# Rearranged loads and scheduling in the cross-attention and MoE kernel: transpose banks, score order, and an output tail split into three parts

A Trainium2 kernel in raw Bass, reviewed for correctness before it was run.

## The reference

~~~python
import numpy as np
import jax
import jax.numpy as jnp
def _softmax(x, axis=-1):
    return jax.nn.softmax(x, axis=axis)
def _gelu(x):
    return jax.nn.gelu(x, approximate=True)
def _silu(x):
    return jax.nn.silu(x)
def _sigmoid(x):
    return jax.nn.sigmoid(x)
def _layernorm(x, axis=-1, eps=1e-05):
    m = jnp.mean(x, axis=axis, keepdims=True)
    v = jnp.var(x, axis=axis, keepdims=True)
    return (x - m) / jnp.sqrt(v + eps)
def _scatter_add(tgt, idx, src, axis=0):
    return tgt.at[idx].add(src)
def _segment_sum(src, seg, n):
    return jax.ops.segment_sum(src, seg, n)
kernel_name = 'mk_xattn_ffn_d1_seqx_r8_110481'
def setup_inputs(seed: int=0):
    np.random.seed(seed)
    _w = jnp.asarray
    def _rec_inputs():
        import jax
        import jax.numpy as jnp
        _rk = jax.random.key(seed)
        x = -0.0005207 + 1.001 * jax.random.normal(jax.random.fold_in(_rk, 1), (2, 512, 128), jnp.float32)
        _lenS = 512 - jax.random.randint(jax.random.fold_in(_rk, 7), (2,), 0, max(1, 512 // 4) + 1, jnp.int32)
        _lenS2 = 77 - jax.random.randint(jax.random.fold_in(_rk, 8), (2,), 0, max(1, 77 // 4) + 1, jnp.int32)
        _ctx_1024P = jax.random.normal(jax.random.fold_in(_rk, 11), (2, 16, 128), jnp.float32)
        _ctx_1024c = jax.random.dirichlet(jax.random.fold_in(_rk, 511), 0.3 * jnp.ones((16,), jnp.float32), (2, 77))
        _ctx_1024t = jnp.einsum('bsk,bkd->bsd', _ctx_1024c, _ctx_1024P)
        _ctx_1024t = _ctx_1024t * jax.lax.rsqrt(jnp.mean(jnp.square(_ctx_1024t)) + 1e-12) * 0.953939
        ctx_1024 = 4.13588e-05 + 0.999923 * (_ctx_1024t + 0.3 * jax.random.normal(jax.random.fold_in(_rk, 611), (2, 77, 128), jnp.float32))
        return (x, ctx_1024)
    x, ctx_1024 = _rec_inputs()
    def _L0_xattn_setup():
        import jax, jax.numpy as jnp
        import numpy as np
        DIM = 128
        DIM_CTX = 128
        DIM_HEAD = 64
        HEADS = 16
        INNER = DIM_HEAD * HEADS
        EPS = 1e-05
        def _split_heads(t):
            b, n, _ = t.shape
            return t.reshape(b, n, HEADS, DIM_HEAD).transpose(0, 2, 1, 3)
        key = jax.random.key(seed)
        ks = jax.random.split(key, 6)
        b, n, m = (2, 128, 512)
        x = jax.random.normal(ks[0], (b, n, DIM), dtype=jnp.float32)
        context = jax.random.normal(ks[1], (b, m, DIM_CTX), dtype=jnp.float32)
        W_q = jax.random.normal(ks[2], (DIM, INNER), dtype=jnp.float32) * DIM ** (-0.5)
        W_kv = jax.random.normal(ks[3], (DIM_CTX, 2 * INNER), dtype=jnp.float32) * DIM_CTX ** (-0.5)
        W_out = jax.random.normal(ks[4], (INNER, DIM), dtype=jnp.float32) * INNER ** (-0.5)
        ln_gamma = jnp.ones((DIM,), dtype=jnp.float32)
        ln_beta = jnp.zeros((DIM,), dtype=jnp.float32)
        return {'x': x, 'context': context, 'W_q': W_q, 'W_kv': W_kv, 'W_out': W_out, 'ln_gamma': ln_gamma, 'ln_beta': ln_beta}
    _L0_xattn_all = _L0_xattn_setup()
    _L0_xattn_in = {k: v for k, v in _L0_xattn_all.items() if k in ('W_q', 'W_kv', 'W_out', 'ln_gamma', 'ln_beta')}
    del _L0_xattn_all
    def _L0_ffn_setup():
        import jax, jax.numpy as jnp
        import numpy as np
        D_MODEL = 128
        D_FF = 512
        NUM_EXPERTS = 8
        TOP_K = 2
        key = jax.random.key(seed)
        ks = jax.random.split(key, 9)
        s = 0.02
        x = jax.random.normal(ks[0], (2, 256, D_MODEL), dtype=jnp.float32)
        Wg = jax.random.normal(ks[1], (D_MODEL, NUM_EXPERTS), dtype=jnp.float32) * s
        bg = jnp.zeros((NUM_EXPERTS,), dtype=jnp.float32)
        W1 = jax.random.normal(ks[2], (NUM_EXPERTS, D_MODEL, D_FF), dtype=jnp.float32) * s
        b1 = jnp.zeros((NUM_EXPERTS, D_FF), dtype=jnp.float32)
        W3 = jax.random.normal(ks[3], (NUM_EXPERTS, D_MODEL, D_FF), dtype=jnp.float32) * s
        b3 = jnp.zeros((NUM_EXPERTS, D_FF), dtype=jnp.float32)
        W2 = jax.random.normal(ks[4], (NUM_EXPERTS, D_FF, D_MODEL), dtype=jnp.float32) * s
        b2 = jnp.zeros((NUM_EXPERTS, D_MODEL), dtype=jnp.float32)
        return {'x': x, 'Wg': Wg, 'bg': bg, 'W1': W1, 'b1': b1, 'W3': W3, 'b3': b3, 'W2': W2, 'b2': b2}
    _L0_ffn_all = _L0_ffn_setup()
    _L0_ffn_in = {k: v for k, v in _L0_ffn_all.items() if k in ('Wg', 'bg', 'W1', 'b1', 'W3', 'b3', 'W2', 'b2')}
    del _L0_ffn_all
    return {'x': x, 'ctx_1024': ctx_1024, 'L0_xattn_W_q': _L0_xattn_in['W_q'], 'L0_xattn_W_kv': _L0_xattn_in['W_kv'], 'L0_xattn_W_out': _L0_xattn_in['W_out'], 'L0_xattn_ln_gamma': _L0_xattn_in['ln_gamma'], 'L0_xattn_ln_beta': _L0_xattn_in['ln_beta'], 'L0_ffn_Wg': _L0_ffn_in['Wg'], 'L0_ffn_bg': _L0_ffn_in['bg'], 'L0_ffn_W1': _L0_ffn_in['W1'], 'L0_ffn_b1': _L0_ffn_in['b1'], 'L0_ffn_W3': _L0_ffn_in['W3'], 'L0_ffn_b3': _L0_ffn_in['b3'], 'L0_ffn_W2': _L0_ffn_in['W2'], 'L0_ffn_b2': _L0_ffn_in['b2']}
def reference(x, ctx_1024, L0_xattn_W_q, L0_xattn_W_kv, L0_xattn_W_out, L0_xattn_ln_gamma, L0_xattn_ln_beta, L0_ffn_Wg, L0_ffn_bg, L0_ffn_W1, L0_ffn_b1, L0_ffn_W3, L0_ffn_b3, L0_ffn_W2, L0_ffn_b2):
    import jax
    import jax.numpy as jnp
    def _L0_xattn_ref(x, context, W_q, W_kv, W_out, ln_gamma, ln_beta):
        import jax, jax.numpy as jnp
        import numpy as np
        DIM = 128
        DIM_CTX = 128
        DIM_HEAD = 64
        HEADS = 16
        INNER = DIM_HEAD * HEADS
        EPS = 1e-05
        def _split_heads(t):
            b, n, _ = t.shape
            return t.reshape(b, n, HEADS, DIM_HEAD).transpose(0, 2, 1, 3)
        scale = DIM_HEAD ** (-0.5)
        mu = jnp.mean(x, axis=-1, keepdims=True)
        var = jnp.mean(jnp.square(x - mu), axis=-1, keepdims=True)
        xn = (x - mu) * jax.lax.rsqrt(var + EPS) * ln_gamma + ln_beta
        q = _split_heads(xn @ W_q) * scale
        kv = context @ W_kv
        k, v = jnp.split(kv, 2, axis=-1)
        k = _split_heads(k)
        v = _split_heads(v)
        sim = jnp.einsum('bhid,bhjd->bhij', q, k)
        attn = jax.nn.softmax(sim, axis=-1)
        out = jnp.einsum('bhij,bhjd->bhid', attn, v)
        b_, h_, n_, d_ = out.shape
        out = out.transpose(0, 2, 1, 3).reshape(b_, n_, h_ * d_)
        return out @ W_out
    def _L0_ffn_ref(x, Wg, bg, W1, b1, W3, b3, W2, b2):
        import jax, jax.numpy as jnp
        import numpy as np
        D_MODEL = 128
        D_FF = 512
        NUM_EXPERTS = 8
        TOP_K = 2
        logits = x @ Wg + bg
        probs = jax.nn.softmax(logits, axis=-1)
        top_v, top_i = jax.lax.top_k(probs, TOP_K)
        top_v = top_v / (top_v.sum(axis=-1, keepdims=True) + 1e-06)
        onehot = jax.nn.one_hot(top_i, NUM_EXPERTS, dtype=x.dtype)
        combine = jnp.einsum('bsk,bske->bse', top_v, onehot)
        out = jnp.zeros_like(x)
        for e in range(NUM_EXPERTS):
            h = jax.nn.silu(x @ W1[e] + b1[e]) * (x @ W3[e] + b3[e])
            out = out + combine[..., e:e + 1] * (h @ W2[e] + b2[e])
        return out
    x = x + _L0_xattn_ref(_layernorm(x, axis=-1), ctx_1024, L0_xattn_W_q, L0_xattn_W_kv, L0_xattn_W_out, L0_xattn_ln_gamma, L0_xattn_ln_beta)
    x = x + _L0_ffn_ref(_layernorm(x, axis=-1), L0_ffn_Wg, L0_ffn_bg, L0_ffn_W1, L0_ffn_b1, L0_ffn_W3, L0_ffn_b3, L0_ffn_W2, L0_ffn_b2)
    return x
_drawn_inputs = setup_inputs
def setup_inputs(seed=0):
    import zlib
    import numpy as np
    out = dict(_drawn_inputs(seed))
    spreads = {'L0_xattn_ln_gamma': (1.0, 0.2),
     'L0_xattn_ln_beta': (0.0, 0.285),
     'L0_ffn_bg': (0.0, 0.1),
     'L0_ffn_b1': (0.0, 0.8),
     'L0_ffn_b3': (0.0, 0.8),
     'L0_ffn_b2': (0.0, 0.517)}
    factors = {'L0_ffn_W1': 7.125, 'L0_ffn_W3': 7.068, 'L0_ffn_W2': 6.473}
    for name, (base, spread) in spreads.items():
        noise = np.random.default_rng([zlib.crc32(name.encode()), seed]).standard_normal(out[name].shape)
        drawn = base * np.exp(spread * noise) if base else spread * noise
        out[name] = jnp.asarray(drawn.astype(out[name].dtype))
    for name, factor in factors.items():
        out[name] = (out[name] * factor).astype(out[name].dtype)
    return out
~~~

## The kernel before

This version passed the check below.

Parts that the change does not touch are left out, as marked.

~~~python
from contextlib import ExitStack
import concourse.bass as bass
from concourse import mybir
F32 = mybir.dt.float32
F32R = mybir.dt.float32r
ALU = mybir.AluOpType
ACT = mybir.ActivationFunctionType
AX = mybir.AxisListType
P = 128
BANK = 512
EPS = 1e-5
HALF_ROOT = -0.5
E_BASE = 2.718281828459045
def build(nc, x, ctx_in, w_q, w_kv, w_out, gamma, beta, w_g, b_g, w_1, b_1, w_3, b_3, w_2, b_2, out):
    B, S, D = x.shape
    M = ctx_in.shape[1]
    INNER = w_q.shape[1]
    DH = 64
    H = INNER // DH
    PAIRS = H // 2
    E = w_1.shape[0]
    FF = w_1.shape[2]
    FC = FF // P
    T = B * S // P
    TB = S // P
    HM = H * M
    CH = -(-HM // P)
    N = B * S
    SCALE = DH ** -0.5
    assert D == P and TB * P == BANK and E == 8
    ctx = ExitStack()
    with ctx:
        def sb(name, shape, dt=F32):
            return ctx.enter_context(nc.sbuf_tensor(name, shape, dt))
        def sem(name):
            return ctx.enter_context(nc.semaphore(name))
        psum = ctx.enter_context(nc.psum_tensor("psum", [P, 8, BANK], F32))
# ... lines 38 to 47 left out
        VECS = 2 * E * FC + E + 2
# ... lines 49 to 69 left out
        NP_ = 4
# ... lines 71 to 90 left out
        comb_dram = nc.dram_tensor("comb_scratch", [E, N], F32, kind="Internal")
# ... lines 92 to 96 left out
        HB = 4
# ... lines 98 to 151 left out
        PER = BANK // (B * M)
# ... lines 153 to 163 left out
        PB = 8
# ... lines 165 to 167 left out
        VO_AT = [-1, -1]
        LEAD = 4
        LAG_T = 3
        ORDER = [(j // 2, j % 2) for j in range(2 * FC)]
        FIRST_ORDER = [(0, 0), (1, 0), (2, 0), (3, 0), (2, 1), (3, 1), (0, 1), (1, 1)]
        LAST_ORDER = [(0, 0), (0, 1), (1, 0), (1, 1), (2, 0), (3, 0), (2, 1), (3, 1)]
        assert FC == 4
        FIRST_SPLIT = [2, 0, 1, 3]
        SPLIT_AT = [3, 4, 5, 6]
# ... lines 177 to 180 left out
        def split_in(parts, tokens_part, e, c):
            if isinstance(e, int) and e == 0 and c < 2:
                return tokens_part[:, 3 * c:3 * c + 3, :]
            return parts[:, c, :, :]
        halves = [range(0, TB), range(TB, T)]
        norms = [halves[0], halves[0], halves[1], halves[1], halves[0], range(TB, T - 1), range(T - 1, T)]
        normed_by = [sum(len(g) for g in norms[:n + 1]) for n in range(len(norms))]
        vo_groups = [(b, range(i, min(i + 4, CH))) for b in range(B) for i in range(0, CH, 4)]
        stage = [("vT", i) for i in range(len(kv_groups))] + [("voT", i) for i in range(len(h_groups))]
        stage += [("xnT", 2)] + [("vo", i) for i, (b, _) in enumerate(vo_groups) if VO_AT[b] < 0]
        pt_groups = [range(i, min(i + 4, CH)) for i in range(0, CH, 4)]
        for t in range(T):
            stage += [("pT", t, i) for i in range(len(pt_groups))]
            stage += [("vo", i) for i, (b, _) in enumerate(vo_groups) if VO_AT[b] == t]
            stage += ([("logits", 0)] if t == T - 2 else []) + [("y", t)]
            if t == T - 3:
                stage += [("xfT", 0)]
        stage += [("xfT", 1), ("logits", 1), ("combT", 0), ("combT", 1)]
        slot = {key: n for n, key in enumerate(stage)}
        def y_bank(e, b):
            return psum[:, (4 if isinstance(e, int) and e == 0 else 6) + b, :]
        def stage_bank(key):
            return psum[:, 7 - slot[key] % 2, :]
        def rows(c):
            return min(P, HM - c * P)
        RANKED = 2 + 2 * TB
        block = ctx.enter_context(nc.Block())
        @block.sync
        def _(sp):
            x_v = x.rearrange("b (t p) d -> p (b t) d", p=P)
            sp.dma_start(x_sb[:, 0:TB, :], x_v[:, 0:TB, :]).then_inc(ld["x0"], 16)
            sp.dma_start(wkv_sb[:, 0:INNER], w_kv[:, 0:INNER]).then_inc(ld["wk"], 16)
            row = 0
            for src in (b_1.rearrange("e (c p) -> (e c) p", p=P), b_3.rearrange("e (c p) -> (e c) p", p=P), b_2[:, :],
                        gamma.rearrange("(o p) -> o p", o=1), beta.rearrange("(o p) -> o p", o=1)):
                sp.dma_start(vec_rows[row:row + src.shape[0], :], src).then_inc(ld["vecs"], 16)
                row += src.shape[0]
            sp.dma_start(wkv_sb[:, INNER:2 * INNER], w_kv[:, INNER:2 * INNER]).then_inc(ld["wv"], 16)
            sp.dma_start(wout_sb[:, :, :], w_out.rearrange("(c p) d -> p c d", p=P)).then_inc(ld["wout"], 16)
            sp.dma_start(wg_sb[:, :], w_g[:, :]).then_inc(ld["router"], 16)
            sp.dma_start(bg_sb[:, :], b_g.partition_broadcast(P)).then_inc(ld["router"], 16)
            def load_expert(e, chunks=range(FC)):
                for c in chunks:
                    cols = slice(c * P, (c + 1) * P)
                    if not isinstance(e, int) or e > 0:
                        sp.wait_ge(w_split, split_count(e - 1, c))
                    sp.dma_start(w_raw[:, c, 0, :], w_1[bass.ds(e, 1), :, cols].rearrange("a k n -> (a k) n")).then_inc(raw_ok[c], 16)
                    sp.dma_start(w_raw[:, c, 1, :], w_3[bass.ds(e, 1), :, cols].rearrange("a k n -> (a k) n")).then_inc(raw_ok[c], 16)
                    sp.dma_start(w_raw[:, c, 2, :], w_2[bass.ds(e, 1), cols, :].rearrange("a k n -> (a k) n")).then_inc(raw_ok[c], 16)
            load_expert(0)
            load_expert(1)
            for b in range(B):
                if b == 1:
                    load_expert(2, range(0, 2))
                half = slice(b * BANK, (b + 1) * BANK)
                sp.wait_ge(st_free, slot[("combT", b)] + 1)
                sp.dma_start(comb_dram[:, half], combT[:, half]).then_inc(comb_st, 16)
                sp.wait_ge(comb_st, 16 * (b + 1))
                for e in range(E):
                    sp.dma_start(cb[:, e, half], comb_dram[e:e + 1, half].partition_broadcast(P)).then_inc(cb_ok if e else cb_first[b], 16)
            load_expert(2, range(2, FC))
            with sp.Fori(3, E) as e:
                load_expert(e)
            out_v = out.rearrange("b (t p) d -> p (b t) d", p=P)
            for b in range(B):
                sp.wait_ge(o_ok, b + 1)
                sp.dma_start(out_v[:, b * TB:(b + 1) * TB, :], xn[:, b * TB:(b + 1) * TB, :]).then_inc(stored, 16)
            sp.wait_ge(stored, 16 * B)
        @block.gpsimd
        def _(pool):
            pool.memset(ident[:, :], 0.0).then_inc(ident_z, 1)
            pool.wait_ge(ident_z, 1)
            pool.affine_select(out=ident[:, :], in_=ident[:, :], compare_op=ALU.not_equal, fill=1.0,
                               base=0, pattern=[[-1, P]], channel_multiplier=1).then_inc(ident_ok, 1)
            pool.memset(neg_half[:, :], HALF_ROOT).then_inc(const_ok, 1)
            pool.memset(lower[:, :, :], 1.0).then_inc(const_ok, 1)
            pool.wait_ge(const_ok, 2)
            pool.affine_select(out=lower[:, :, :], in_=lower[:, :, :], compare_op=ALU.is_gt, fill=0.0,
                               base=0, pattern=[[1, E], [-1, E]], channel_multiplier=0).then_inc(const_ok, 1)
            pool.memset(euler[:, :, :], E_BASE).then_inc(const_ok, 1)
            pool.memset(acc[:, :, :], 0.0).then_inc(acc_z, 1)
            def rstd_step(n):
                tiles = slice(norms[n].start, norms[n].stop)
                pool.wait_ge(ln_mv, normed_by[n])
                pool.tensor_scalar(rstd[:, tiles], mv[:, tiles, 1], EPS, None, ALU.add).then_inc(ln_pool, 1)
                pool.wait_ge(ln_pool, 2 * n + 1)
                pool.tensor_tensor(rstd[:, tiles], rstd[:, tiles], neg_half[:, tiles], ALU.pow).then_inc(ln_pool, 1)
            for n in range(4):
                rstd_step(n)
# ... lines 270 to 273 left out
            def add_x(t):
                pool.wait_ge(st_free, slot[("y", t)] + 1)
                pool.tensor_tensor(x2[:, t, :], x_sb[:, t, :], xf[:, t, :], ALU.add).then_inc(x2_ok, 1)
            for t in range(T):
                if t >= LAG_T:
# ... lines 279 to 288 left out
                if t == 0:
                    second = slice(TB, T)
                    pool.wait_ge(st_free, slot[("xnT", 2)] + 1)
                    pool.tensor_tensor(xn_lo[:, second, :], xnT[:, second, :], xn_hi[:, second, :].bitcast(F32),
                                       ALU.subtract).then_inc(xn_ok[2], 1)
# ... lines 294 to 306 left out
            def accumulate(e, halves=range(B)):
                for b in halves:
                    pool.wait_ge(y_used, 2 * e + (b + 3))
                    pool.wait_ge(acc_ok, 2 * e + (b + 1))
                    pool.tensor_tensor(acc[:, b, :], acc[:, b, :], y_c[:, b, :], ALU.add).then_inc(acc_ok, 1)
            for c in range(1, FC // 2):
                lo_part(1, c)
            with pool.Fori(1, E - 1) as e:
                for c in range(FC // 2, FC):
                    lo_part(e, c)
                lo_part(e + 1, 0)
                accumulate(e - 1)
                lo_part(e + 1, 1)
            for c in range(FC // 2, FC):
                lo_part(E - 1, c)
            accumulate(E - 2)
            accumulate(E - 1, [0])
        @block.scalar
        def _(act):
            act.dma_start(ctx_sb[:, :, :], ctx_in.rearrange("b m d -> m b d")).then_inc(ld["ctx"], 16)
            act.dma_start(x_sb[:, TB:T, :], x.rearrange("b (t p) d -> p (b t) d", p=P)[:, TB:T, :]).then_inc(ld["x1"], 16)
            act.dma_start(wq_sb[:, :], w_q[:, :]).then_inc(ld["wq"], 16)
            def empty_xnT(n, bank):
                tiles = slice(xn_tiles[n].start, xn_tiles[n].stop)
                for dst in (xn_hi, xnT):
                    ins = act.activation(dst[:, tiles, :], bank[:, 0:len(xn_tiles[n]) * P].rearrange("p (a d) -> p a d", d=P),
                                         ACT.Identity, scale=gamma_sb, bias=beta_sb)
                return ins
            for n, (kind, i) in enumerate(plan):
                bank = psum[:, n % PB, :]
                act.wait_ge(pre_mm, n + 1)
                if kind == "ctxT":
                    ins = act.activation(ctxT[:, :], bank[:, 0:B * M], ACT.Copy)
                elif kind == "vecs":
                    ins = act.activation(vecs[:, :], bank[:, 0:VECS], ACT.Copy)
                elif kind == "wqT":
                    ins = act.activation(wqT[:, 4 * i:4 * i + 4, :], bank.rearrange("p (a d) -> p a d", d=P), ACT.Copy)
                elif kind == "kT":
                    g = kv_groups[i]
                    ins = act.activation(kT[:, g.start:g.stop, :],
                                         bank[:, 0:len(g) * B * M].rearrange("p (a m) -> p a m", a=len(g)), ACT.Copy)
                elif kind == "xnT":
                    if i == 0:
# ... lines 350 to 355 left out
            def logits_of(b):
                return stage_bank(("logits", b))[:, 0:TB * E].rearrange("p (t e) -> p t e", e=E)
            def w_hi_part(e, c):
                act.wait_ge(raw_ok[c], 48 * e + 48)
                if isinstance(e, int) and e == 0:
# ... lines 361 to 364 left out
                act.activation(split_in(w_hi, xn_hi, e, c), w_raw[:, c, :, :], ACT.Copy).then_inc(hi_w, 1)
            def empty_stage(key, dst, src):
                act.wait_ge(st_mm, slot[key] + 1)
                act.activation(dst, src, ACT.Copy).then_inc(st_free, 1)
            def empty_xfT(b):
                half = slice(b * BANK, (b + 1) * BANK)
                act.wait_ge(st_mm, slot[("xfT", b)] + 1)
                act.activation(xf_hi[:, half], stage_bank(("xfT", b)), ACT.Copy).then_inc(xf_hi_ok, 1)
                act.activation(xfT[:, half], stage_bank(("xfT", b)), ACT.Copy).then_inc(st_free, 1)
            def exps(t):
                act.wait_ge(s_sub, t + 1)
                act.activation(prob[:, t % NP_, :], prob[:, t % NP_, :], ACT.Exp).then_inc(s_exp, 1)
            for i, g in enumerate(kv_groups):
# ... lines 378 to 380 left out
            for i, (par, g) in enumerate(h_groups):
                act.wait_ge(st_mm, slot[("voT", i)] + 1)
                act.activation(head_cols(voT, par, g), bank_heads(stage_bank(("voT", i)), g), ACT.Copy).then_inc(st_free, 1)
                if i == 3:
                    exps(1)
            def empty_chunks(key, g, dst):
                full = [c for c in g if rows(c) == P]
                src = stage_bank(key).rearrange("p (a d) -> p a d", d=P)
# ... lines 389 to 392 left out
                ins.then_inc(st_free, 1)
            act.wait_ge(st_mm, slot[("xnT", 2)] + 1)
            empty_xnT(2, stage_bank(("xnT", 2))).then_inc(st_free, 1)
            exps(2)
            for i, (b, g) in enumerate(vo_groups):
                if VO_AT[b] < 0:
                    act.wait_ge(st_mm, slot[("vo", i)] + 1)
                    empty_chunks(("vo", i), g, vo[:, b])
            for t in range(T):
                for i, g in enumerate(pt_groups):
                    act.wait_ge(st_mm, slot[("pT", t, i)] + 1)
                    if i == 0 and t >= 2:
                        act.wait_ge(st_mm, slot[("y", t - 2)] + 1)
                    empty_chunks(("pT", t, i), g, probT[:, t % 2])
                if t + LAG_T < T:
                    exps(t + LAG_T)
                for i, (b, g) in enumerate(vo_groups):
                    if VO_AT[b] == t:
                        act.wait_ge(st_mm, slot[("vo", i)] + 1)
                        empty_chunks(("vo", i), g, vo[:, b])
                if t == T - 2:
                    empty_stage(("logits", 0), lg[:, :, :], logits_of(0))
                    act.wait_ge(r_pr, 1)
                    act.activation(pr[:, :, :], pr[:, :, :], ACT.Exp).then_inc(r_act, 1)
                    act.wait_ge(r_act, 1)
                    act.preload_act_table(ACT.Silu)
                if t < T - 1:
                    empty_stage(("y", t), xf[:, t, :], stage_bank(("y", t))[:, 0:P])
                if t == T - 3:
                    empty_xfT(0)
                if t in SPLIT_AT:
                    w_hi_part(0, FIRST_SPLIT[SPLIT_AT.index(t)])
            def experts(e, first, last):
                if not first:
                    hi_part(2 * FC * e - 1, (2 * FC - 1) % HB)
                act.activation(b1_now[:, :], b13T[:, 0, bass.ds(FC * e, FC)], ACT.Copy).then_inc(b1_ok, 1)
                for j, (c, _) in enumerate(order_of(e)):
                    u = 2 * FC * e + j
                    act.wait_ge(g1a, u + 1)
                    act.wait_ge(gate_ok, u + 1)
                    if j == 0:
                        act.wait_ge(b1_ok, e + 1)
                    act.activation(silu[:, j % 2, :], psum[:, j % 2, :], ACT.Silu,
                                   bias=b1_now[:, c:c + 1]).then_inc(silu_ok, 1)
                    if first and j == 0:
                        empty_stage(("y", T - 1), xf[:, T - 1, :], stage_bank(("y", T - 1))[:, 0:P])
                    if first and j == 2:
                        empty_xfT(1)
                    if j > 0:
                        hi_part(u - 1, (j - 1) % HB)
                    if isinstance(e, int) and e == 1 and j == 2:
                        empty_combT(1)
                    if first and j == 3:
# ... lines 446 to 467 left out
        def _(dve):
# ... lines 469 to 476 left out
            stat = [0]
            def ln_stats(src, tiles):
                for t in tiles:
                    dve.bn_stats(stats[:, t, :], src[:, t, :]).then_inc(ln_stat, 1)
                    stat[0] += 1
                for k, t in enumerate(tiles):
                    dve.wait_ge(ln_stat, stat[0] - len(tiles) + k + 1)
                    dve.bn_aggr(mv[:, t, :], stats[:, t, :]).then_inc(ln_mv, 1)
            def ln_apply(n, src, dst):
                dve.wait_ge(ln_pool, 2 * n + 2)
                for t in norms[n]:
                    dve.tensor_scalar(dst[:, t, :], src[:, t, :], mv[:, t, 0:1], rstd[:, t:t + 1],
                                      ALU.subtract, ALU.mult).then_inc(ln_out, 1)
            dve.wait_ge(ld["x0"], 16)
            ln_stats(x_sb, halves[0])
            ln_apply(0, x_sb, xn)
            dve.wait_ge(ln_out, TB)
            ln_stats(xn, halves[0])
            dve.wait_ge(ld["x1"], 16)
            ln_stats(x_sb, halves[1])
            ln_apply(1, xn, xn)
# ... lines 498 to 514 left out
            def sums(t):
                dve.wait_ge(s_exp, t + 1)
                dve.tensor_reduce(rowsum[:, t, :], heads(t), AX.X, ALU.add).then_inc(s_dve, 1)
                chain[0] += 1
                dve.wait_ge(s_dve, chain[0])
                dve.reciprocal(rowsum[:, t, :], rowsum[:, t, :]).then_inc(s_rcp, 1)
            for t in range(T):
# ... lines 522 to 525 left out
                if t >= NP_:
                    dve.wait_ge(st_mm, slot[("pT", t - NP_, len(pt_groups) - 1)] + 1)
                dve.tensor_tensor(heads(t), scores(t),
                                  negmax[:, t, :].rearrange("p (h o) -> p h o", o=1).broadcast_to([P, H, M]),
                                  ALU.add).then_inc(s_sub, 1)
                if t == 0:
                    ln_apply(3, xn, xn)
# ... lines 533 to 538 left out
            sums(T - 1)
            dve.wait_ge(s_sub, T)
            dve.sem_inc(gate_ok, 2)
            dve.sem_inc(y_used, 2)
            dve.wait_ge(ld["router"], 32)
            dve.wait_ge(const_ok, 4)
            route = [0]
# ... lines 546 to 551 left out
            def xf_lo_part(b):
                half = slice(b * BANK, (b + 1) * BANK)
                dve.wait_ge(xf_hi_ok, b + 1)
                dve.wait_ge(st_free, slot[("xfT", b)] + 1)
                dve.tensor_tensor(xf_lo[:, half], xfT[:, half], xf_hi[:, half].bitcast(F32), ALU.subtract).then_inc(xf_lo_ok, 1)
            def shift_logits(b):
                lgb = logit[b]
                dve.wait_ge(st_free, slot[("logits", b)] + 1)
                link(dve.tensor_tensor(lgb[:, :, :], lgb[:, :, :],
                                       bg_sb[:, :].rearrange("p (o e) -> p o e", o=1).broadcast_to([P, TB, E]), ALU.add))
# ... lines 562 to 577 left out
            def combine_weights(b):
                prb = expo[b]
                dve.wait_ge(r_exp1 if b else r_act, 1)
                link(dve.tensor_reduce(red[:, :], prb[:, :, :], AX.X, ALU.add))
                link(dve.reciprocal(red[:, :], red[:, :]))
                link(dve.tensor_tensor(prb[:, :, :], prb[:, :, :], over_e(red[:, :]), ALU.mult))
                link(dve.tensor_tensor(prb[:, :, :], prb[:, :, :], rank[:, :, :], ALU.mult))
                link(dve.tensor_reduce(red[:, :], prb[:, :, :], AX.X, ALU.add))
                link(dve.tensor_scalar(red[:, :], red[:, :], 1e-6, None, ALU.add))
                link(dve.reciprocal(red[:, :], red[:, :]))
                dve.tensor_tensor(comb[:, b * TB:(b + 1) * TB, :], prb[:, :, :], over_e(red[:, :]), ALU.mult).then_inc(comb_ok, 1)
            def late_stats(t):
                dve.wait_ge(x2_ok, t + 1)
                ln_stats(x2, [t])
            xf_lo_part(0)
            shift_logits(0)
            late_stats(T - 4)
            late_stats(T - 3)
            rank_logits(0)
            late_stats(T - 2)
            combine_weights(0)
            def lo_part(u, j):
                dve.wait_ge(hhi_ok, u + 1)
                dve.tensor_tensor(h_lo[:, j % HB, :], h[:, j % 2, :], h_hi[:, j % HB, :].bitcast(F32),
                                  ALU.subtract).then_inc(hlo_ok, 1)
            def combine(e, b):
                dve.wait_ge(g2_ok, 2 * FC * e + (HB + 1 + max(j for j, (_, half) in enumerate(order_of(e)) if half == b)))
                dve.wait_ge(acc_ok, 2 * e + (b + 1))
                dve.scalar_tensor_tensor(out=y_c[:, b, :], in0=y_bank(e, b), scalar=b2T[:, bass.ds(e, 1)],
                                         in1=cb[:, bass.ds(e, 1), b * BANK:(b + 1) * BANK].rearrange("p a n -> p (a n)"),
                                         op0=ALU.add, op1=ALU.mult).then_inc(y_used, 1)
            def gate(e, j, c):
                u = 2 * FC * e + j
                if not isinstance(u, int) or u >= 2:
                    dve.wait_ge(hlo_ok, u - 1)
                dve.wait_ge(g1b, u + 1)
                dve.wait_ge(silu_ok, u + 1)
                dve.scalar_tensor_tensor(out=h[:, j % 2, :], in0=psum[:, 2 + j % 2, :],
                                         scalar=b13T[:, 1, bass.ds(FC * e + c, 1)], in1=silu[:, j % 2, :],
                                         op0=ALU.add, op1=ALU.mult).then_inc(gate_ok, 1)
            def finish_norm():
                ln_apply(5, x2, xf)
                late_stats(T - 1)
                ln_apply(6, x2, xf)
            def experts(e, first):
                between = {0: finish_norm, 2: lambda: xf_lo_part(1), 3: lambda: shift_logits(1),
                           4: lambda: rank_logits(1), 7: lambda: combine_weights(1)} if first else {}
                for j, (c, _) in enumerate(order_of(e)):
                    gate(e, j, c)
                    if j > 0 or not first:
                        lo_part(2 * FC * e + j - 1, (j - 1) % HB)
                    if j in between:
                        between[j]()
                    if 0 < j <= B and not (isinstance(e, int) and e < 2):
                        combine(e - 1, j - 1)
                    if isinstance(e, int) and e == 1 and j in (5, 6):
                        dve.wait_ge(cb_first[j - 5], 16)
                        combine(0, j - 5)
            experts(0, True)
            experts(1, False)
            dve.wait_ge(cb_ok, 16 * (E - 1) * B)
            with dve.Fori(2, E - 1) as e:
                experts(e, False)
            experts(E - 1, False)
            lo_part(2 * FC * E - 1, (2 * FC - 1) % HB)
            for b in range(B):
                combine(E - 1, b)
            dve.wait_ge(y_used, 2 * E + 2)
            dve.tensor_tensor(acc[:, 1, :], acc[:, 1, :], y_c[:, 1, :], ALU.add).then_inc(acc_last, 1)
            for b in range(B):
                dve.wait_ge(o_mm, b + 1)
                half = slice(b * TB, (b + 1) * TB)
                dve.tensor_tensor(xn[:, half, :], x2[:, half, :], psum[:, 4 + b, :].rearrange("p (t d) -> p t d", d=P),
                                  ALU.add).then_inc(o_ok, 1)
        @block.tensor
        def _(pe):
            def mm3(dst, w_h, w_l, m_h, m_l):
                pe.matmul(dst, w_h, m_h, start=True, stop=False)
                pe.matmul(dst, w_l, m_h, start=False, stop=False)
                return pe.matmul(dst, w_h, m_l, start=False, stop=True)
            def open_pre(n):
                if n >= PB:
                    for who, s in (("a", pre_act), ("d", pre_dve)):
                        if who in emptied_by[plan[n - PB][0]]:
                            pe.wait_ge(s, empties(n - PB, who))
                return psum[:, n % PB, :]
            def both_parities(banks, g, done, left, right):
                for k, pair in enumerate(g):
                    for par in range(2):
                        r = slice(DH * par, DH * par + DH)
                        ins = pe.matmul(bank_heads(banks[par], g)[:, :, k * M:(k + 1) * M], left[r, pair, :],
                                        right[r, pair, :].rearrange("p (b m) -> p b m", b=B),
# ... lines 670 to 682 left out
            for n, (kind, i) in enumerate(plan):
# ... lines 684 to 691 left out
                if kind == "ctxT":
                    pe.wait_ge(ld["ctx"], 16)
                    for b in range(B):
                        ins = pe.transpose(bank[:, b * M:(b + 1) * M], ctx_sb[:, b, :], ident[0:M, 0:M])
# ... lines 696 to 698 left out
                elif kind == "vecs":
                    pe.wait_ge(ld["vecs"], 80)
                    ins = pe.transpose(bank[:, 0:VECS], vec_rows[:, :], ident[0:VECS, 0:VECS])
                elif kind == "wqT":
                    if i == 0:
                        pe.wait_ge(ld["wq"], 16)
                    for k in range(4):
                        pair = 4 * i + k
# ... lines 707 to 709 left out
                else:
                    if i == 0:
                        pe.wait_ge(ld["wk"], 16)
                        pe.wait_ge(pre_act, 1)
                    for k, pair in enumerate(kv_groups[i]):
                        ins = pe.matmul(bank[:, k * B * M:(k + 1) * B * M], wkv_sb[:, pair * P:(pair + 1) * P],
                                        ctxT[:, :], start=True, stop=True)
                ins.then_inc(pre_mm, 1)
            def score_mm(t):
                b = t // TB
                for n, tiles in enumerate(xn_tiles):
                    if t == tiles.start:
                        pe.wait_ge(xn_ok[n], 1)
                if t >= 2:
                    pe.wait_ge(s_sub, t - 1)
                for k in range(3):
                    cols = slice(k * BANK, min((k + 1) * BANK, HM))
                    ins = mm3(psum[:, 3 * (t % 2) + k, 0:cols.stop - cols.start], xn_hi[:, t, :], xn_lo[:, t, :],
                              g_hi[:, b, cols], g_lo[:, b, cols])
                ins.then_inc(s_mm, 1)
            def open_stage(key):
                if slot[key] >= 2:
                    pe.wait_ge(st_free, slot[key] - 1)
                return stage_bank(key)
            def value_T(i):
                bank = open_stage(("vT", i))
                for k, pair in enumerate(kv_groups[i]):
                    ins = pe.matmul(bank[:, k * B * M:(k + 1) * B * M],
                                    wkv_sb[:, INNER + pair * P:INNER + (pair + 1) * P], ctxT[:, :], start=True, stop=True)
                ins.then_inc(st_mm, 1)
            def value_out(i):
                pe.wait_ge(st_free, slot[("vT", i // 2)] + 1)
                both_parities([open_stage(("voT", i)), open_stage(("voT", i + 1))], h_groups[i][1], st_mm, wout_sb, vT)
            def emptied(n):
                pe.wait_ge(pre_act, empties(n, "a"))
                pe.wait_ge(pre_dve, empties(n, "d"))
            pe.wait_ge(ld["wv"], 16)
            emptied(max(n for n in range(len(plan)) if n % PB == 7))
            value_T(0)
            emptied(place[("g", len(h_groups) - 1)])
            score_mm(0)
            emptied(len(plan) - 1)
            for i in range(1, len(kv_groups)):
                value_T(i)
            score_mm(1)
            pe.wait_ge(ld["wout"], 16)
            value_out(0)
            score_mm(2)
            for i in range(2, len(h_groups), 2):
                value_out(i)
            tokens_T(2, open_stage(("xnT", 2))).then_inc(st_mm, 1)
            for t in range(3, LEAD):
                score_mm(t)
            def value_chunks(i):
                b, g = vo_groups[i]
                pe.wait_ge(st_free, slot[("voT", len(h_groups) - 1)] + 1)
                bank = open_stage(("vo", i))
                for k, c in enumerate(g):
                    ins = pe.transpose(bank[0:rows(c), k * P:(k + 1) * P], voT[:, b, c * P:c * P + rows(c)], ident[:, :])
                ins.then_inc(st_mm, 1)
            def router_mm(kind, b):
                bank = open_stage((kind, b))
                if kind == "xfT":
                    pe.wait_ge(ln_out, 2 * T + TB * (b + 1))
                elif kind == "logits":
                    pe.wait_ge(st_free, slot[("xfT", b)] + 1)
                else:
                    pe.wait_ge(comb_ok, b + 1)
                for k in range(TB):
# ... lines 779 to 786 left out
                ins.then_inc(st_mm, 1)
            pe.wait_ge(ld["router"], 32)
            LAG = 3
            def up(e, j):
# ... lines 791 to 795 left out
                pe.wait_ge(gate_ok, u + 1)
                mm3(psum[:, j % 2, :], w_h[:, 0, :], w_l[:, 0, :], xf_hi[:, half], xf_lo[:, half]).then_inc(g1a, 1)
                mm3(psum[:, 2 + j % 2, :], w_h[:, 1, :], w_l[:, 1, :], xf_hi[:, half], xf_lo[:, half]).then_inc(g1b, 1)
            def down(e, j):
                order = order_of(e)
# ... lines 801 to 805 left out
                if j == mine[0] and isinstance(e, int) and e < 2:
                    pe.wait_ge(*((y_used, b + 1) if e == 0 else (st_free, slot[("combT", B - 1)] + 1)))
                elif j == mine[0]:
                    pe.wait_ge(y_used, 2 * e + (b + 1))
                dst = y_bank(e, b)
                pe.matmul(dst, w_h[:, 2, :], h_hi[:, j % HB, :], start=(j == mine[0]), stop=False)
# ... lines 812 to 818 left out
            for i, (b, _) in enumerate(vo_groups):
                if VO_AT[b] < 0:
                    value_chunks(i)
            pe.wait_ge(ld["router"], 32)
            for t in range(T):
                pe.wait_ge(s_norm, t + 1)
# ... lines 825 to 841 left out
                for i, (b, g) in enumerate(vo_groups):
                    if VO_AT[b] == t or t == 0 and VO_AT[b] < 0:
                        pe.wait_ge(st_free, slot[("vo", i)] + 1)
                for c in range(CH):
                    if c % 4 == 0:
                        pe.wait_ge(st_free, slot[("pT", t, c // 4)] + 1)
                    ins = pe.matmul(bank[:, 0:P], probT[0:rows(c), t % 2, c, :], vo[0:rows(c), t // TB, c, :],
                                    start=(c == 0), stop=(c == CH - 1))
# ... lines 850 to 856 left out
            for j in range(2 * FC):
                k = j + LAG
                if k == FC:
                    pe.wait_ge(xf_lo_ok, 2)
                up(1, k - 2 * FC) if k >= 2 * FC else up(0, k)
                down(0, j)
                if j == 0:
                    router_mm("logits", 1)
                elif j in (3, 7):
                    router_mm("combT", j // 4)
            steady(1)
            with pe.Fori(2, E - 1) as e:
                steady(e)
            for j in range(2 * FC):
                if j + LAG < 2 * FC:
                    up(E - 1, j + LAG)
                down(E - 1, j)
            for b in range(B):
                pe.wait_ge(*((acc_last, 1) if b else (acc_ok, 2 * E + 1)))
                for k in range(TB):
                    ins = pe.transpose(psum[:, 4 + b, k * P:(k + 1) * P], acc[:, b, k * P:(k + 1) * P], ident[:, :])
                ins.then_inc(o_mm, 1)
_INS = ['x', 'ctx_1024', 'L0_xattn_W_q', 'L0_xattn_W_kv', 'L0_xattn_W_out', 'L0_xattn_ln_gamma', 'L0_xattn_ln_beta',
        'L0_ffn_Wg', 'L0_ffn_bg', 'L0_ffn_W1', 'L0_ffn_b1', 'L0_ffn_W3', 'L0_ffn_b3', 'L0_ffn_W2', 'L0_ffn_b2']
_OUTS = [((2, 512, 128), 'float32')]
def kernel(**inputs):
    import numpy as _np
    import concourse.bacc as _bacc
    from concourse import mybir as _mybir
    from concourse.bass_utils import run_bass_kernel_spmd as _run
    nc = _bacc.Bacc("TRN2", target_bir_lowering=False, num_devices=1)
    arrays, args = {}, []
    for name in _INS:
        a = _np.ascontiguousarray(inputs[name])
        arrays[f"in_{name}_dram"] = a
        args.append(nc.dram_tensor(f"in_{name}_dram", a.shape, _mybir.dt.from_np(a.dtype), kind="ExternalInput").ap())
    for i, (shape, dtype) in enumerate(_OUTS):
        dt = _mybir.dt.from_np(_np.dtype(dtype))
        args.append(nc.dram_tensor(f"out_{i}_dram", shape, dt, kind="ExternalOutput").ap())
# ... lines 896 to 900 left out
~~~

## The change

The change shortens stalls at the start, middle and end of the kernel. The K weights and the query weights are loaded ahead of the token halves, the fourth score tile is issued earlier, and ACT splits expert 0's weights before it empties each attention output. The last chunk group of the final three probability transposes gets PSUM banks that the scores no longer need, so it need not wait for the alternating stage banks. The tail is cut into parts of four, two and two token tiles, each with its own bank, so that combine, add, transpose, residual and store overlap.

~~~diff
--- before.py
+++ after.py
@@ -196,21 +196,29 @@
             if t == T - 3:
                 stage += [("xfT", 0)]
         stage += [("xfT", 1), ("logits", 1), ("combT", 0), ("combT", 1)]
         slot = {key: n for n, key in enumerate(stage)}
+        OUT_PARTS = [slice(0, TB), slice(TB, TB + TB // 2), slice(TB + TB // 2, T)]
+        def out_bank(tiles):
+            n = OUT_PARTS.index(tiles)
+            return psum[:, 3 + n, 0:(tiles.stop - tiles.start) * P].rearrange("p (t d) -> p t d", d=P)
         def y_bank(e, b):
             return psum[:, (4 if isinstance(e, int) and e == 0 else 6) + b, :]
+        def own_bank(key):
+            return key[0] == "pT" and key[1] >= T - 3 and key[2] == 2
         def stage_bank(key):
+            if own_bank(key):
+                return psum[:, 4 + key[1] % 2, :]
             return psum[:, 7 - slot[key] % 2, :]
         def rows(c):
             return min(P, HM - c * P)
         RANKED = 2 + 2 * TB
         block = ctx.enter_context(nc.Block())
         @block.sync
         def _(sp):
             x_v = x.rearrange("b (t p) d -> p (b t) d", p=P)
+            sp.dma_start(wkv_sb[:, 0:INNER], w_kv[:, 0:INNER]).then_inc(ld["wk"], 16)
             sp.dma_start(x_sb[:, 0:TB, :], x_v[:, 0:TB, :]).then_inc(ld["x0"], 16)
-            sp.dma_start(wkv_sb[:, 0:INNER], w_kv[:, 0:INNER]).then_inc(ld["wk"], 16)
             row = 0
             for src in (b_1.rearrange("e (c p) -> (e c) p", p=P), b_3.rearrange("e (c p) -> (e c) p", p=P), b_2[:, :],
                         gamma.rearrange("(o p) -> o p", o=1), beta.rearrange("(o p) -> o p", o=1)):
                 sp.dma_start(vec_rows[row:row + src.shape[0], :], src).then_inc(ld["vecs"], 16)
@@ -241,12 +249,12 @@
             load_expert(2, range(2, FC))
             with sp.Fori(3, E) as e:
                 load_expert(e)
             out_v = out.rearrange("b (t p) d -> p (b t) d", p=P)
-            for b in range(B):
-                sp.wait_ge(o_ok, b + 1)
-                sp.dma_start(out_v[:, b * TB:(b + 1) * TB, :], xn[:, b * TB:(b + 1) * TB, :]).then_inc(stored, 16)
-            sp.wait_ge(stored, 16 * B)
+            for n, tiles in enumerate(OUT_PARTS):
+                sp.wait_ge(o_ok, n + 1)
+                sp.dma_start(out_v[:, tiles, :], xn[:, tiles, :]).then_inc(stored, 16)
+            sp.wait_ge(stored, 16 * len(OUT_PARTS))
         @block.gpsimd
         def _(pool):
             pool.memset(ident[:, :], 0.0).then_inc(ident_z, 1)
             pool.wait_ge(ident_z, 1)
@@ -323,10 +331,10 @@
             accumulate(E - 1, [0])
         @block.scalar
         def _(act):
             act.dma_start(ctx_sb[:, :, :], ctx_in.rearrange("b m d -> m b d")).then_inc(ld["ctx"], 16)
+            act.dma_start(wq_sb[:, :], w_q[:, :]).then_inc(ld["wq"], 16)
             act.dma_start(x_sb[:, TB:T, :], x.rearrange("b (t p) d -> p (b t) d", p=P)[:, TB:T, :]).then_inc(ld["x1"], 16)
-            act.dma_start(wq_sb[:, :], w_q[:, :]).then_inc(ld["wq"], 16)
             def empty_xnT(n, bank):
                 tiles = slice(xn_tiles[n].start, xn_tiles[n].stop)
                 for dst in (xn_hi, xnT):
                     ins = act.activation(dst[:, tiles, :], bank[:, 0:len(xn_tiles[n]) * P].rearrange("p (a d) -> p a d", d=P),
@@ -415,14 +423,14 @@
                     act.wait_ge(r_pr, 1)
                     act.activation(pr[:, :, :], pr[:, :, :], ACT.Exp).then_inc(r_act, 1)
                     act.wait_ge(r_act, 1)
                     act.preload_act_table(ACT.Silu)
+                if t in SPLIT_AT:
+                    w_hi_part(0, FIRST_SPLIT[SPLIT_AT.index(t)])
                 if t < T - 1:
                     empty_stage(("y", t), xf[:, t, :], stage_bank(("y", t))[:, 0:P])
                 if t == T - 3:
                     empty_xfT(0)
-                if t in SPLIT_AT:
-                    w_hi_part(0, FIRST_SPLIT[SPLIT_AT.index(t)])
             def experts(e, first, last):
                 if not first:
                     hi_part(2 * FC * e - 1, (2 * FC - 1) % HB)
                 act.activation(b1_now[:, :], b13T[:, 0, bass.ds(FC * e, FC)], ACT.Copy).then_inc(b1_ok, 1)
@@ -599,13 +607,14 @@
             def lo_part(u, j):
                 dve.wait_ge(hhi_ok, u + 1)
                 dve.tensor_tensor(h_lo[:, j % HB, :], h[:, j % 2, :], h_hi[:, j % HB, :].bitcast(F32),
                                   ALU.subtract).then_inc(hlo_ok, 1)
-            def combine(e, b):
+            def combine(e, b, cols=slice(0, BANK)):
                 dve.wait_ge(g2_ok, 2 * FC * e + (HB + 1 + max(j for j, (_, half) in enumerate(order_of(e)) if half == b)))
                 dve.wait_ge(acc_ok, 2 * e + (b + 1))
-                dve.scalar_tensor_tensor(out=y_c[:, b, :], in0=y_bank(e, b), scalar=b2T[:, bass.ds(e, 1)],
-                                         in1=cb[:, bass.ds(e, 1), b * BANK:(b + 1) * BANK].rearrange("p a n -> p (a n)"),
+                dve.scalar_tensor_tensor(out=y_c[:, b, cols], in0=y_bank(e, b)[:, cols], scalar=b2T[:, bass.ds(e, 1)],
+                                         in1=cb[:, bass.ds(e, 1), b * BANK + cols.start:b * BANK + cols.stop]
+                                         .rearrange("p a n -> p (a n)"),
                                          op0=ALU.add, op1=ALU.mult).then_inc(y_used, 1)
             def gate(e, j, c):
                 u = 2 * FC * e + j
                 if not isinstance(u, int) or u >= 2:
@@ -639,17 +648,17 @@
             with dve.Fori(2, E - 1) as e:
                 experts(e, False)
             experts(E - 1, False)
             lo_part(2 * FC * E - 1, (2 * FC - 1) % HB)
-            for b in range(B):
-                combine(E - 1, b)
-            dve.wait_ge(y_used, 2 * E + 2)
-            dve.tensor_tensor(acc[:, 1, :], acc[:, 1, :], y_c[:, 1, :], ALU.add).then_inc(acc_last, 1)
-            for b in range(B):
-                dve.wait_ge(o_mm, b + 1)
-                half = slice(b * TB, (b + 1) * TB)
-                dve.tensor_tensor(xn[:, half, :], x2[:, half, :], psum[:, 4 + b, :].rearrange("p (t d) -> p t d", d=P),
-                                  ALU.add).then_inc(o_ok, 1)
+            combine(E - 1, 0)
+            for n, tiles in enumerate(OUT_PARTS[1:]):
+                cols = slice(tiles.start * P - BANK, tiles.stop * P - BANK)
+                combine(E - 1, 1, cols)
+                dve.wait_ge(y_used, 2 * E + 2 + n)
+                dve.tensor_tensor(acc[:, 1, cols], acc[:, 1, cols], y_c[:, 1, cols], ALU.add).then_inc(acc_last, 1)
+            for n, tiles in enumerate(OUT_PARTS):
+                dve.wait_ge(o_mm, n + 1)
+                dve.tensor_tensor(xn[:, tiles, :], x2[:, tiles, :], out_bank(tiles), ALU.add).then_inc(o_ok, 1)
         @block.tensor
         def _(pe):
             def mm3(dst, w_h, w_l, m_h, m_l):
                 pe.matmul(dst, w_h, m_h, start=True, stop=False)
@@ -727,9 +736,11 @@
                     ins = mm3(psum[:, 3 * (t % 2) + k, 0:cols.stop - cols.start], xn_hi[:, t, :], xn_lo[:, t, :],
                               g_hi[:, b, cols], g_lo[:, b, cols])
                 ins.then_inc(s_mm, 1)
             def open_stage(key):
-                if slot[key] >= 2:
+                if own_bank(key):
+                    pe.wait_ge(s_sub, T)
+                elif slot[key] >= 2:
                     pe.wait_ge(st_free, slot[key] - 1)
                 return stage_bank(key)
             def value_T(i):
                 bank = open_stage(("vT", i))
@@ -756,11 +767,12 @@
             value_out(0)
             score_mm(2)
             for i in range(2, len(h_groups), 2):
                 value_out(i)
+                if 2 + i // 2 < LEAD:
+                    score_mm(2 + i // 2)
             tokens_T(2, open_stage(("xnT", 2))).then_inc(st_mm, 1)
-            for t in range(3, LEAD):
-                score_mm(t)
+            assert LEAD == 4
             def value_chunks(i):
                 b, g = vo_groups[i]
                 pe.wait_ge(st_free, slot[("voT", len(h_groups) - 1)] + 1)
                 bank = open_stage(("vo", i))
@@ -870,12 +882,12 @@
             for j in range(2 * FC):
                 if j + LAG < 2 * FC:
                     up(E - 1, j + LAG)
                 down(E - 1, j)
-            for b in range(B):
-                pe.wait_ge(*((acc_last, 1) if b else (acc_ok, 2 * E + 1)))
-                for k in range(TB):
-                    ins = pe.transpose(psum[:, 4 + b, k * P:(k + 1) * P], acc[:, b, k * P:(k + 1) * P], ident[:, :])
+            for n, tiles in enumerate(OUT_PARTS):
+                pe.wait_ge(*((acc_last, n) if n else (acc_ok, 2 * E + 1)))
+                for k, t in enumerate(range(tiles.start, tiles.stop)):
+                    ins = pe.transpose(out_bank(tiles)[:, k, :], acc[:, t // TB, (t % TB) * P:(t % TB + 1) * P], ident[:, :])
                 ins.then_inc(o_mm, 1)
 _INS = ['x', 'ctx_1024', 'L0_xattn_W_q', 'L0_xattn_W_kv', 'L0_xattn_W_out', 'L0_xattn_ln_gamma', 'L0_xattn_ln_beta',
         'L0_ffn_Wg', 'L0_ffn_bg', 'L0_ffn_W1', 'L0_ffn_b1', 'L0_ffn_W3', 'L0_ffn_b3', 'L0_ffn_W2', 'L0_ffn_b2']
 _OUTS = [((2, 512, 128), 'float32')]
~~~

## The check

The check is the build for the chip, then a run in the instruction-level simulator with its race detector on. The run must end, and the outputs must be finite and agree with the reference within bounds. The ways it can end:

A. it passes
B. a data race: two accesses to the same memory (SBUF, PSUM or DRAM) that nothing orders, a PSUM bank conflict among them
C. a semaphore race: a wait that different increments can meet, or an increment or clear that is not ordered with a wait and can change what the wait sees
D. deadlock or hang: instructions wait on each other for ever, whether the build finds the cycle, the simulator stops, or the run times out
E. NaN or inf turns up in an output or on the way
F. wrong values: finite, but they differ from the reference by more than the check allows
G. a read of memory that was never written or still holds another tile's data, or an access out of bounds
H. the build refuses the kernel: no space, an operand or instruction that the hardware rules do not allow, or a check of the builder such as low-precision accumulation
I. the chip stops the program with an error

## The review, before the run

Sizes used: B=2, T=8, TB=4, M=77, HM=1232, CH=10, E=8, FC=4.

**Own banks for late transposes.** `own_bank` picks `("pT",5,2)`, `("pT",6,2)` and `("pT",7,2)`, at slots 38, 43 and 48, in banks 5, 4 and 5.
- Odd score tiles use banks 3–5. The last reader is the DVE subtraction for tile 7, and `pe.wait_ge(s_sub, T)` covers it.
- This wait adds no cycle. ACT runs `exps(7)` at t=4, which already waits for `s_sub` 8 before it empties y(4), and pT(5,1) already needs that emptying.
- Bank 5 is reused by t=7 only after y(5), whose chunk-8 matmul waits for `slot[("pT", t, c // 4)] + 1`.
- Expert 0's `down` later writes banks 4 and 5. The y(6) and y(7) matmuls come first on PE and wait for those banks to be emptied.

**Remaining stage banks.** Slot parity still counts the own-bank slots. Slot 39 (bank 6) waits for 38 releases, so slot 37 is empty. Slot 40 (bank 7) waits for 39, and its last user was slot 36. Slots 44, 45, 49 and 50 hold likewise. ACT makes the `st_free` increments in slot order.

**Earlier score tile.** The loop runs i=2 and i=4, and `2 + i // 2 < LEAD` fires once, for tile 3. `score_mm(3)` needs `s_sub` ≥ 2. That subtraction depends on score 1, issued earlier, and on no later `voT`. Banks 3–5 are disjoint from stage banks 6 and 7. The `s_mm` order stays 0, 1, 2, 3.

**Moved weight split.** `w_hi_part` now precedes the emptying of y(t). It waits on `raw_ok[c]`, fed by expert 0 loads that SP issues without waits. The xn_hi tiles it overwrites at t=4 and t=5 (0–2 and 3–5) were read by score matmuls that precede pT(t) on PE, and ACT has already waited for pT(t). The waits of the e=0 branch are not shown, which leaves some doubt.

**Load order.** x0, wk, x1 and wq each have their own semaphore, so order does not matter.

**Tail counts.**
- `y_used` starts at 2 and reaches 16 after expert 6. `combine(7,0)` makes 17, which pool's `accumulate(7,[0])` awaits. The two half combines make 18 and 19, matching `2 * E + 2 + n`.
- `acc_ok` is 16 after expert 6 and 17 after pool's last add, matching `2 * E + 1`.
- `acc_last` reaches 1 and then 2; PE waits for n=1 and n=2.
- `o_mm` and `o_ok` reach 3, and `stored` reaches 48.

**Tail memory.** This deserves the least trust, because bank 3 is a new output bank and was a gate bank.
- Its last reader is DVE `gate` at j=7.
- DVE then runs `lo_part(2 * FC * E - 1, …)`, which waits for ACT's copy of that gate result. `combine(7,0)`, pool and PE's `acc_ok` wait follow, so the transposes come after the read.
- Banks 4 and 5 have been idle since expert 0 was combined.
- Expert 7's accumulators are in banks 6 and 7, so the second half combine reads bank 7 while PE writes bank 4.
- DVE reads bank 3 while PE fills 4 or 5. Separate banks avoid the collision described in the Trainium skill's "PSUM — Partial Sum Buffer".
- DVE's second add touches acc columns 256–511 while PE reads 0–255, so they are disjoint.

**Indices.** Tiles 4:6 and 6:8 give columns 0:256 and 256:512. `acc[:, t // TB, (t % TB) * P : …]` matches `out_bank(tiles)[:, k, :]`. Both half combines wait for the last `down` of half 1. The default `cols` leaves other callers unchanged.

**Numerics.** The same operations run on the same values, only split by column.

Chances: A 88%, B 4%, C 2%, D 3%, E 0.5%, F 1%, G 0.5%, H 0.7%, I 0.3%.
Forecast: A

## The result

The version passed the check.

## Which parts matter

Each of these was run through the same check:

- the change without its part at lines 211 to 248 (from `sp.dma_start(x_sb[:, 0:TB, :], x_v[:, 0:TB, :]).then_inc(ld["x0"], 16)`) of the kernel before: failed with a data race ("RaceCondition: Single-core race (core 0) / READ(xn) without proper synchronization with prior op WRITE(xn) which is DVE instruction #298, but this READ is only synchronized with DVE instructions through #297. The current op is SDMA packets on HWDGE queue of SP (qSPDynamicHW) engines 0,1,2,3,4,5,6,7,8,9,10,11,12,13,14,15 (#126 on engine 0). / Prior Instruction I-1422 : DVE TensorTensor wait:S[o_mm]>=3 out=[dt.float32@xn_set+768:[[1024, 128], [1, 256]]] in=[dt.float32@x2_set+768:[[1024, 128], [1, 256]], dt.float32@psum_set+2560:[[4096, 128], [1, 256]]] op=")
- the change without its part at lines 327 to 419 (from `act.dma_start(x_sb[:, TB:T, :], x.rearrange("b (t p) d -> p (b t) d", `) of the kernel before: deadlocked ("DeadlockException: Deadlock detected! / simulate(): machine quiescent with 25 timeline(s) still parked — deadlock: /   core 0 I-1020: parked on SemWait { wait: SyncWait { sync_type: semaphore, id: 130, ant_name: Some("x2_ok"), wait_mode: sem_ge_imm, wait_value: Some(6), wait_reg: None }, receive_overhead_ns: 7 }")
- the change without its part at lines 643 to 731 (from `for b in range(B):`) of the kernel before: failed with a data race ("PsumBankConflict: PSUM bank conflict (core 0): DVE READ(psum) and the earlier PE WRITE(psum) both use PSUM bank 4, partitions 0-31, and nothing orders them: the earlier instruction is PE instruction #940 and engine DVE is only synchronized with PE instructions through #938. Two engines may not access one 2048-byte PSUM bank within the same 32-partition quadrant at the same time, reads included and whether or not their bytes overlap (here partitions 0-127 on PE and 0-127 on DVE): the bank is one single-ported RAM per partition and the hardware does not ar")

## Why

**Tail counts.** OUT_PARTS gives tiles 0:4, 4:6 and 6:8, so DVE on `o_mm` and SP on `o_ok` must each count to three.
- SP waits `sp.wait_ge(o_ok, n + 1)` before each store, and `stored` must reach 48.
- The run without the part at lines 211 to 248 kept two stores against three DVE adds. Its second store covered tiles 4:8 but waited only for `o_ok` 2.
- That run failed on a READ of `xn` against a DVE write at `xn_set+768`, 256 columns, which waits for `S[o_mm]>=3`. 768 is tile 6, and psum offset 2560 is bank 5, so the write is the third residual add. The third `o_ok` wait therefore carries real weight.

**Tail banks.** PE writes part n to `psum[:, 3 + n, …]` and DVE reads `out_bank(tiles)` after `dve.wait_ge(o_mm, n + 1)`.
- The run without the part at lines 643 to 731 left DVE reading `psum[:, 4 + b, :]` after `o_mm` 1, while PE puts part 1 in bank 4.
- The tool reported a conflict on bank 4, with DVE synchronized only through PE #938 and the write at #940. That fits part 1's transposes following part 0's. The attribution is read from the message and the code.

**Tail sums.** `combine(E - 1, 1, cols)` runs twice, so `y_used` ends at 18 and then 19, and DVE waits `2 * E + 2 + n`. Had the wait stayed at `2 * E + 2`, the second add would no longer have waited for its own combine (not run). PE transposes parts 1 and 2 only after `acc_last` 1 and 2. Part 0 waits for `acc_ok` 17, which Pool's `accumulate(E - 1, [0])` supplies.

**Bank 3 reuse.** Bank 3 held gate inputs. DVE reads it in `gate` at j=7, then runs `lo_part` and `combine(E - 1, 0)`. Pool's add and PE's `acc_ok` wait follow, so the read precedes the transposes.

**Own banks.** pT(5,2), pT(6,2) and pT(7,2) sit at slots 38, 43 and 48, in banks 5, 4 and 5. `pe.wait_ge(s_sub, T)` puts them after the last score read.
- The same order also follows by another route. pT(5,1) waits for y(4) to be emptied, and ACT runs `exps(7)`, which waits for `s_sub` 8, before that.
- So the new wait looks redundant. The third run removed it too, but put the old `st_free` wait back in its place, so it does not settle the point.

**Weight split.** The run without the part at lines 327 to 419 deadlocked.
- The printed wait, `x2_ok` at 6, matches DVE's `late_stats(T - 3)`. In DVE order this stands after `shift_logits(0)`, which waits for logits slot 44 to be emptied.
- The increment belongs to Pool's `add_x(5)`, which waits for y(5), slot 39. If DVE had passed `shift_logits(0)`, slot 39 was already empty. Pool was then held before `add_x(5)`, in lines left out.
- By the diff's line numbers the new `w_hi_part` call goes in before line 419, while the old call is deleted at 423–424, outside the removed range. That run probably had neither call, so expert 0's split was never issued. That Pool waits for that split is likely but not printed.
- The run therefore does not show that the new order is required. The earlier kernel passed with the old one.

**Not settled.** The load swaps, the earlier score tile and the need for the `s_sub` wait were never isolated. The start value of `acc_ok` and parts of Pool's token loop stand in lines left out.

## On a chip

The pass says nothing on whether the rearranged loads, the extra banks or the three-part tail save time on a chip; nothing shown measures that. The skill page "PSUM — Partial Sum Buffer" says the chip does not arbitrate bank collisions, so there too each bank's users must be ordered by waits, such as `o_mm` and `acc_ok` in the tail.

## The review in hindsight

The forecast was right. The deciding step was the count of the tail: `y_used` 17, 18, 19, `acc_last` 1 and 2, and `o_mm` and `o_ok` to 3. Two of the runs with a part left out failed exactly where one side of that count or bank map kept its old form.

Bank 3 was named as the least trusted place and was closed by a chain of real lines, from `gate` through `lo_part` and `combine` to PE's wait. The review also argued correctly that `s_sub` 8 already precedes y(4) being emptied. It used this to rule out a cycle and did not add that the same chain makes the new wait look redundant.

One small flaw: "`acc_ok` is 16 after expert 6" was stated as a fact. Seven experts give 14 visible increments, so the count rests on a start value of 2 that stands in lines left out. The final waits fit that value, but it deserved the same caveat that was given to the hidden e=0 branch.

## What to carry to other kernels

When a two-part tail becomes three parts, recount every semaphore and every bank index on all engines that take part: producer, transposer, adder and store. In the runs here, SP left at the old count gave a data race, and DVE left at the old counts and bank map gave a PSUM bank conflict. When a run with a part left out fails, check by line numbers what was really removed, since a moved call whose insertion and deletion fall in different parts can vanish altogether.
